# A change to a kernel

A Trainium2 kernel in Tile for eight cores. Each change is traced through the code before it is run; then its result is given, and at the end why.

## The inputs

From the reference program:

~~~python
kernel_name = 'mk_xattn_seq_d2_seqx_r2_cbe095'
~~~

The reference program's inputs, by name, type and shape, before any split over the cores:

~~~text
x: bfloat16 [4, 1024, 512]
ctx_1024: bfloat16 [4, 64, 512]
fside_Bx16xSxS2_0: bfloat16 [4, 16, 1024, 64]
L0_xattn_wq: bfloat16 [512, 1024]
L0_xattn_bq: bfloat16 [1024]
L0_xattn_wk: bfloat16 [512, 1024]
L0_xattn_bk: bfloat16 [1024]
L0_xattn_wv: bfloat16 [512, 1024]
L0_xattn_bv: bfloat16 [1024]
L0_xattn_wo: bfloat16 [1024, 512]
L0_xattn_bo: bfloat16 [512]
L0_xattn_ln_g: bfloat16 [512]
L0_xattn_ln_b: bfloat16 [512]
L1_xattn_ln1_g: bfloat16 [512]
L1_xattn_ln1_b: bfloat16 [512]
L1_xattn_ln2_g: bfloat16 [512]
L1_xattn_ln2_b: bfloat16 [512]
L1_xattn_ln3_g: bfloat16 [512]
L1_xattn_ln3_b: bfloat16 [512]
L1_xattn_a1_wq: bfloat16 [512, 512]
L1_xattn_a1_wk: bfloat16 [512, 512]
L1_xattn_a1_wv: bfloat16 [512, 512]
L1_xattn_a1_wo: bfloat16 [512, 512]
L1_xattn_a1_bo: bfloat16 [512]
L1_xattn_a2_wq: bfloat16 [512, 512]
L1_xattn_a2_wk: bfloat16 [512, 512]
L1_xattn_a2_wv: bfloat16 [512, 512]
L1_xattn_a2_wo: bfloat16 [512, 512]
L1_xattn_a2_bo: bfloat16 [512]
L1_xattn_ff_w1: bfloat16 [512, 4096]
L1_xattn_ff_b1: bfloat16 [4096]
L1_xattn_ff_w2: bfloat16 [2048, 512]
L1_xattn_ff_b2: bfloat16 [512]
L1_xattn_d_q1: bfloat16 [1]
L1_xattn_d_k1: bfloat16 [1]
L1_xattn_d_v1: bfloat16 [1]
L1_xattn_d_w1: bfloat16 [1]
L1_xattn_d_q2: bfloat16 [1]
L1_xattn_d_k2: bfloat16 [1]
L1_xattn_d_v2: bfloat16 [1]
L1_xattn_d_w2: bfloat16 [1]
~~~

## The kernel

This version passes the check below.

~~~python
import ml_dtypes
import numpy as np
import concourse.bass as bass
import concourse.tile as tile
from concourse import mybir
from concourse.libnrt import (
    TRN2_NUM_CORES_PER_NODE,
    PhysicalAddress,
    get_dma_mask_from_physical,
    logical_to_physical_core_id,
)
A = mybir.ActivationFunctionType
O = mybir.AluOpType
D = mybir.dt
X = mybir.AxisListType.X
BF = D.bfloat16
F16 = D.float16
F32 = D.float32
I16 = D.int16
NODE = TRN2_NUM_CORES_PER_NODE
SCALE = 32 ** -0.5
SAFE = 80.0
QK_MAX = 32 * 128 * 128
IDENT, IDENT2, NEG, HOT, INDK, IND16 = 0, 128, 256, 384, 448, 450
NCON = 1474
def input_shard_spec():
    bt = ("core_a", "core_b")
    return {
        "x": (bt, "hbm", None),
        "ctx_1024": (bt, None, None),
        "fside_Bx16xSxS2_0": (bt, None, "hbm", None),
    }
def _phys(logical, odd):
    return logical_to_physical_core_id(logical, odd, trn_type="TRN2")
def _consts():
    c = np.zeros((128, NCON), np.float32)
    c[:, 0:128] = np.eye(128)
    c[:, 128:256] = 2 * np.eye(128)
    c[:, 256:384] = -np.eye(128)
    for b in range(2):
        for m in range(32):
            c[:, HOT + 32 * b + m] = 1.0 if m % 2 == b else 0.0
    for p in range(128):
        c[p, INDK + p // 64] = 1.0
    for h in range(16):
        c[h, IND16 + 64 * h:IND16 + 64 * h + 64] = 1.0
    return c.astype(ml_dtypes.bfloat16)
def kernel(tc: tile.TileContext, ins: dict, outs: list) -> None:
    nc = tc.nc
    V, S, T, G = nc.vector, nc.scalar, nc.tensor, nc.gpsimd
    L0 = {k[9:]: v for k, v in ins.items() if k.startswith("L0_xattn_")}
    L1 = {k[9:]: v for k, v in ins.items() if k.startswith("L1_xattn_")}
    groups = [list(range(8))]
    ctab = nc.inline_tensor(_consts())
    ET = mybir.EngineType
    with (
        tc.sbuf_pool(name="cst", bufs=1) as cst,
        tc.sbuf_pool(name="act", bufs=1) as act,
        tc.sbuf_pool(name="wk", bufs=4) as wk,
        tc.sbuf_pool(name="ep", bufs=1) as ep,
        tc.tile_pool(name="dr", bufs=4, space=bass.MemoryType.DRAM) as dr,
        tc.psum_pool(name="psS", bufs=2) as psS,
        tc.psum_pool(name="psM", bufs=1) as psM,
        tc.psum_pool(name="psA", bufs=2) as psA,
    ):
        turn = [0]
        def mtile(shape, dt=F32, bank=None):
            if bank is None:
                bank = turn[0]
                turn[0] ^= 1
            return psM.tile(shape, dt, tag=f"m{bank}", name=f"m{bank}")
        def atile(shape, dt=F32):
            return psA.tile(shape, dt, tag="a", name="a")
        def stile(shape, dt=F32):
            return psS.tile(shape, dt, tag="s", name="s")
        l0p = tc.sbuf_pool(name="l0w", bufs=1)
        l0w = l0p.__enter__()
        def load(out, in_):
            nc.sync.dma_start(out=out, in_=in_)
        def load_w(pool, ap, kt, n, name):
            t = big[name] if name in big else pool.tile([128, kt, n], BF, name=name)
            load(t[:], ap[:, :].rearrange("(k p) n -> p k n", p=128))
            return t
        vrow0 = cst.tile([24, 128], BF, name="vrow0")
        vrow1 = cst.tile([56, 128], BF, name="vrow1")
        def load_vec(dst, r0, ap, n):
            load(dst[r0:r0 + n, :], ap[:].rearrange("(r e) -> r e", e=128))
        big = {}
        for nm, shp in (("wq0", [128, 4, 1024]), ("wk0", [128, 4, 1024]), ("bias", [128, 16, 4, 64]),
                        ("wv0", [128, 4, 1024]), ("wo0", [128, 8, 512]), ("q0", [128, 8, 512]), ("xT", [128, 4, 512])):
            big[nm] = l0w.tile(shp, BF, name=nm) if nm == "xT" else ep.tile(shp, BF, name=nm, tag="E", bufs=6)
        x_sb = l0w.tile([128, 4, 512], BF, name="x_sb")
        con = cst.tile([128, NCON], BF, name="con")
        ctx_sb = l0w.tile([64, 512], BF, name="ctx_sb")
        load(con[:, 0:450], ctab[:, 0:450])
        load(x_sb[:], ins["x"][0].rearrange("(p t) d -> p t d", t=4))
        load_vec(vrow0, 0, L0["bq"], 8)
        load_vec(vrow0, 8, L0["bk"], 8)
        load_vec(vrow0, 16, L0["bv"], 8)
        load(ctx_sb[:], ins["ctx_1024"][0])
        wq0 = load_w(l0w, L0["wq"], 4, 1024, "wq0")
        dlr = cst.tile([1, 8], BF, name="dlr")
        dkeys = ["d_q1", "d_k1", "d_v1", "d_w1", "d_q2", "d_k2", "d_v2", "d_w2"]
        def load_d(i):
            load(dlr[0:1, i:i + 1], L1[dkeys[i]][:].unsqueeze(0))
        wk0 = load_w(l0w, L0["wk"], 4, 1024, "wk0")
        load_d(0)
        bias = big["bias"]
        fs = ins["fside_Bx16xSxS2_0"][0].rearrange("h (p t) k -> p h t k", t=4)
        for hh in range(2):
            load(bias[:, 8 * hh:8 * hh + 8], fs[:, 8 * hh:8 * hh + 8])
            load_d(1 + hh)
        load(con[:, 450:], ctab[:, 450:])
        load_d(3)
        rows = cst.tile([128, 512], BF, name="rows")
        ones = cst.tile([128, 128], BF, name="ones")
        V.memset(ones[:], 1.0)
        brow = [(ones[32 * i:32 * i + 1, :], rows[32 * i:32 * i + 1, :]) for i in range(4)]
        def load_row(i, ap):
            load(rows[32 * i:32 * i + 1, :], ap[:].unsqueeze(0))
        wv0 = load_w(l0w, L0["wv"], 4, 1024, "wv0")
        load_row(0, L0["bo"])
        load_d(4)
        wo0 = load_w(l0w, L0["wo"], 8, 512, "wo0")
        load_d(5)
        gb0 = l0w.tile([128, 2, 512], BF, name="gb0")
        load(gb0[:, 0, :], L0["ln_g"][:].partition_broadcast(128))
        load(gb0[:, 1, :], L0["ln_b"][:].partition_broadcast(128))
        load_d(6)
        load_d(7)
        w1k = load_w(l0w, L1["a1_wk"], 4, 512, "w1k")
        load_vec(vrow1, 0, L1["ln1_g"], 4)
        load_vec(vrow1, 4, L1["ln1_b"], 4)
        w1v = load_w(l0w, L1["a1_wv"], 4, 512, "w1v")
        load_vec(vrow1, 8, L1["ln2_g"], 4)
        load_vec(vrow1, 12, L1["ln2_b"], 4)
        w1q = load_w(l0w, L1["a1_wq"], 4, 512, "w1q")
        load_vec(vrow1, 16, L1["ln3_g"], 4)
        load_vec(vrow1, 20, L1["ln3_b"], 4)
        w2k = load_w(l0w, L1["a2_wk"], 4, 512, "w2k")
        load_vec(vrow1, 24, L1["ff_b1"], 32)
        load_row(1, L1["a1_bo"])
        load_row(2, L1["a2_bo"])
        load_row(3, L1["ff_b2"])
        w2v = load_w(l0w, L1["a2_wv"], 4, 512, "w2v")
        w2o = load_w(l0w, L1["a2_wo"], 4, 512, "w2o")
        w2q = load_w(act, L1["a2_wq"], 4, 512, "w2q")
        w1o = load_w(act, L1["a1_wo"], 4, 512, "w1o")
        ident = con[:, IDENT:IDENT + 128]
        ident2 = con[:, IDENT2:IDENT2 + 128]
        negid = con[:, NEG:NEG + 128]
        indk = con[:, INDK:INDK + 2]
        ind16 = con[0:16, IND16:IND16 + 1024]
        def rstd_of(mv, eps):
            t = wk.tile([128, 8], F32, name="lnt", bufs=6)
            v, w, a = t[:, 0:1], t[:, 1:2], t[:, 3:4]
            ti = wk.tile([128, 2], D.int32, name="lni", bufs=6)
            V.tensor_scalar(v, mv[:, 1:2], eps, None, op0=O.add)
            V.tensor_scalar(w, mv[:, 1:2], -0.5, -0.5 * eps, op0=O.mult, op1=O.add)
            V.tensor_scalar(ti[:, 0:1], v.bitcast(D.int32), 1, None, op0=O.logical_shift_right)
            V.tensor_scalar(ti[:, 1:2], ti[:, 0:1], -1.0, float(0x5F3759DF), op0=O.mult, op1=O.add)
            cur = ti[:, 1:2].bitcast(F32)
            for i in range(2):
                nx = t[:, 4 + i:5 + i]
                V.scalar_tensor_tensor(a, cur, w, cur, op0=O.mult, op1=O.mult)
                V.scalar_tensor_tensor(nx, a, 1.5, cur, op0=O.add, op1=O.mult)
                cur = nx
            return cur
        def rstd_n(var, eps, n):
            t = wk.tile([128, 5, n], F32, name="lnt2", bufs=4)
            ti = wk.tile([128, 2, n], D.int32, name="lni2", bufs=4)
            v, w, a = t[:, 0], t[:, 1], t[:, 2]
            V.tensor_scalar(v, var, eps, None, op0=O.add)
            V.tensor_scalar(w, var, -0.5, -0.5 * eps, op0=O.mult, op1=O.add)
            V.tensor_scalar(ti[:, 0], v.bitcast(D.int32), 1, None, op0=O.logical_shift_right)
            V.tensor_scalar(ti[:, 1], ti[:, 0], -1.0, float(0x5F3759DF), op0=O.mult, op1=O.add)
            cur = ti[:, 1].bitcast(F32)
            for i in range(2):
                nx = t[:, 3 + i]
                V.tensor_tensor(a, cur, cur, op=O.mult)
                V.tensor_tensor(a, a, w, op=O.mult)
                V.scalar_tensor_tensor(nx, a, 1.5, cur, op0=O.add, op1=O.mult)
                cur = nx
            return cur
        def ln_stats(src, eps):
            st = wk.tile([128, 6], F32, name="st", bufs=6)
            V.bn_stats(st[:], src)
            mv = wk.tile([128, 2], F32, name="mv", bufs=6)
            V.bn_aggr(mv[:], st[:])
            return mv[:, 0:1], rstd_of(mv, eps)
        def transpose_aff(dst, src, nt, gcol, bcol, on_act=False, mt=None):
            p = (mt or mtile)([128, 4, nt, 128], BF)
            for d in range(4):
                for i in range(nt):
                    T.transpose(p[:, d, i, :], src[:, i, 128 * d:128 * d + 128], ident)
            for d in range(4):
                o, i_ = dst[:, d, 0:128 * nt], p[:, d].rearrange("p i q -> p (i q)")
                g, b = vec1[:, gcol + d:gcol + d + 1], vec1[:, bcol + d:bcol + d + 1]
                if on_act and d % 2:
                    S.activation(o, i_, A.Identity, bias=b, scale=g)
                else:
                    V.tensor_scalar(o, i_, g, b, op0=O.mult, op1=O.add)
        def quant(dst, src, i, on_act, tag="q16"):
            shp = list(src.shape)
            n = int(np.prod(shp[1:]))
            q = wk.tile([shp[0], n], I16, name="q16", tag=tag, bufs=3)
            qv = q[:] if len(shp) == 2 else q[:].rearrange("p (a b) -> p a b", a=shp[1])
            if on_act:
                S.activation(qv, src, A.Identity, scale=inv[0:shp[0], i:i + 1])
            else:
                V.tensor_scalar(qv, src, inv[0:shp[0], i:i + 1], None, op0=O.mult)
            V.tensor_scalar(dst, qv, 127.0, -128.0, op0=O.min, op1=O.max)
        def bias_row(p, i, nn=slice(0, 512), **kw):
            T.matmul(p, brow[i][0], brow[i][1][:, nn], **kw)
        xT = big["xT"]
        n1 = l0w.tile([128, 4, 512], BF, name="n1")
        V.memset(n1[:, 0, :], 0.0)
        p = stile([128, 512])
        for i in range(8):
            T.matmul(p[:], n1[:, 0, 0:128], n1[:, 0, :], start=True, stop=True)
        for t in range(4):
            p = mtile([128, 4, 128], BF)
            for d in range(4):
                T.transpose(p[:, d, :], x_sb[:, t, 128 * d:128 * d + 128], ident)
            V.tensor_copy(xT[:, :, 128 * t:128 * t + 128], p[:])
        pv = mtile([128, 24], BF)
        T.transpose(pv[:], vrow0[:], ident[0:24, 0:24])
        vec0 = cst.tile([128, 24], F32, name="vec0")
        V.tensor_copy(vec0[:], pv[:])
        bk8 = cst.tile([128, 8], F32, name="bk8")
        V.tensor_scalar(bk8[:], vec0[:, 8:16], 0.125, None, op0=O.mult)
        ctxT = cst.tile([128, 4, 64], BF, name="ctxT")
        pc = mtile([128, 4, 64], BF)
        for d in range(4):
            T.transpose(pc[:, d, :], ctx_sb[:, 128 * d:128 * d + 128], ident[0:64, 0:64])
        V.tensor_copy(ctxT[:], pc[:])
        kbd = l0w.tile([128, 8, 128], BF, name="kbd")
        vbd = l0w.tile([128, 8, 128], BF, name="vbd")
        k2bd = act.tile([128, 4, 256], BF, name="k2bd")
        v2bd = l0w.tile([128, 4, 128], BF, name="v2bd")
        Oslow = act.tile([128, 4, 512], BF, name="Oslow")
        for z in (kbd, vbd, k2bd, v2bd, Oslow):
            G.memset(z[:], 0.0)
        q0 = big["q0"]
        def l0_q(c):
            p = atile([128, 512])
            for k in range(4):
                T.matmul(p[:], wq0[:, k, 128 * c:128 * c + 128], xT[:, k, :], start=k == 0, stop=k == 3)
            S.activation(q0[:, c, :], p[:], A.Identity, bias=vec0[:, c:c + 1])
        def ctx_proj(w, nch, p):
            for c in range(nch):
                for k in range(4):
                    T.matmul(p[:, c, :], w[:, k, 128 * c:128 * c + 128], ctxT[:, k, :], start=k == 0, stop=k == 3)
            return p
        with tc.manual_schedule(engines={ET.PE}):
            for c in range(5):
                l0_q(c)
            p = ctx_proj(wk0, 8, mtile([128, 8, 64], bank=0))
            for c in range(5, 8):
                l0_q(c)
        for j in range(2):
            sl = slice(64 * j, 64 * j + 64)
            V.scalar_tensor_tensor(kbd[sl, :, sl], p[sl, :, :], 0.125,
                                   bk8[sl, :].unsqueeze(2).to_broadcast([64, 8, 64]), op0=O.mult, op1=O.add)
        VW0 = l0w.tile([128, 8, 512], BF, name="VW0")
        def l0_values():
            p = ctx_proj(wv0, 8, mtile([128, 8, 64], bank=0))
            for j in range(2):
                sl = slice(64 * j, 64 * j + 64)
                V.tensor_tensor(vbd[sl, :, sl], p[sl, :, :], vec0[sl, 16:24].unsqueeze(2).to_broadcast([64, 8, 64]),
                                op=O.add)
            for c in range(8):
                p = atile([128, 512])
                T.matmul(p[:], vbd[:, c, :], wo0[:, c, :], start=True, stop=True)
                S.copy(VW0[:, c, :], p[:])
        vec1 = cst.tile([128, 56], F32, name="vec1")
        dl = cst.tile([128, 8], F32, name="dl")
        inv = cst.tile([128, 9], F32, name="inv")
        der = cst.tile([128, 7], F32, name="der")
        unsafe = cst.tile([1, 2], D.int32, name="unsafe")
        hot = cst.tile([128, 64], BF, name="hot")
        def vectors():
            pv = mtile([128, 56], BF, bank=1)
            T.transpose(pv[:], vrow1[:], ident[0:56, 0:56])
            V.tensor_copy(vec1[:], pv[:])
        def scalars():
            pd = mtile([128, 8], bank=1)
            T.matmul(pd[:], ones[0:1, :], dlr[:], start=True, stop=True)
            V.tensor_copy(dl[:], pd[:])
            V.reciprocal(inv[:, 0:8], dl[:])
            for i in range(2):
                G.tensor_tensor(der[:, 2 * i:2 * i + 1], dl[:, 4 * i:4 * i + 1], dl[:, 4 * i + 1:4 * i + 2], op=O.mult)
                G.tensor_scalar(der[:, 2 * i:2 * i + 1], der[:, 2 * i:2 * i + 1], SCALE, None, op0=O.mult)
                G.tensor_tensor(der[:, 2 * i + 1:2 * i + 2], dl[:, 4 * i + 2:4 * i + 3],
                                dl[:, 4 * i + 3:4 * i + 4], op=O.mult)
            G.tensor_scalar(der[:, 4:5], der[:, 1:2], float(2 ** 24), None, op0=O.mult)
            flg = cst.tile([128, 5], F32, name="flg")
            G.tensor_scalar(flg[:, 2:3], dl[:, 3:4], 1 / 255.4, None, op0=O.is_ge)
            for i in range(2):
                G.tensor_tensor(flg[:, 0:1], der[:, 2 * i:2 * i + 1], der[:, 2 * i:2 * i + 1], op=O.mult)
                G.tensor_scalar(flg[:, 3 + i:4 + i], flg[:, 0:1], (SAFE / QK_MAX) ** 2, None, op0=O.is_le)
            G.tensor_tensor(flg[:, 3:4], flg[:, 3:4], flg[:, 2:3], op=O.mult)
            V.tensor_scalar(unsafe[:], flg[0:1, 3:5], -1.0, 1.0, op0=O.mult, op1=O.add)
            G.tensor_tensor(der[:, 6:7], der[:, 2:3], flg[:, 4:5], op=O.mult)
            G.tensor_tensor(der[:, 5:6], der[:, 0:1], flg[:, 3:4], op=O.mult)
            G.tensor_scalar(inv[:, 8:9], dl[:, 3:4], -1.0, flg[:, 3:4], op0=O.add, op1=O.mult)
            G.tensor_scalar(inv[:, 8:9], inv[:, 8:9], 1.0, None, op0=O.add)
            G.tensor_scalar(hot[:], con[:, HOT:HOT + 64], inv[:, 8:9], None, op0=O.mult)
        x1 = act.tile([128, 4, 512], BF, name="x1")
        kvo = [act.tile([128, 2, 1024], BF, name=f"kvo{i}") for i in range(2)]
        kvp = [act.tile([128, 2, 1024], BF, name=f"kvp{i}") for i in range(2)]
        Qbd = [act.tile([128, 4, 2, 256], BF, name=f"Qbd{i}") for i in range(2)]
        for z in Qbd:
            G.memset(z[:], 0.0)
        st0 = [{} for _ in range(4)]
        def l0_scores(t):
            s = stile([128, 16, 64])
            sf = s[:].rearrange("p h k -> p (h k)")
            for n in range(2):
                T.matmul(sf[:, 512 * n:512 * n + 512], ident2, bias[:, 8 * n:8 * n + 8, t, :], start=True, stop=False)
                for c in range(4 * n, 4 * n + 4):
                    T.matmul(sf[:, 128 * c:128 * c + 128], q0[:, c, 128 * t:128 * t + 128], kbd[:, c, :],
                             start=False, stop=c == 4 * n + 3)
            mx = wk.tile([128, 16], BF, name="mx")
            V.tensor_reduce(mx[:], s[:], axis=X, op=O.max)
            st0[t].update(s=s, sf=sf, mx=mx)
        def l0_softmax(t):
            s, sf, mx = st0[t]["s"], st0[t]["sf"], st0[t]["mx"]
            pm = mtile([16, 128], bank=1)
            T.matmul(pm[:], mx[:], negid, start=True, stop=True)
            nm = wk.tile([16, 128], BF, name="nm")
            S.copy(nm[:], pm[:])
            for n in range(2):
                T.matmul(sf[:, 512 * n:512 * n + 512], nm[:], ind16[:, 512 * n:512 * n + 512], start=False, stop=True,
                         skip_group_check=True)
            e = l0w.tile([128, 16, 64], BF, name="e0", bufs=3)
            S.activation(e[:], s[:], A.Exp)
            st0[t]["e"] = e
        def l0_sum(t):
            e = st0[t]["e"]
            sm = wk.tile([128, 16], F32, name="sm")
            V.tensor_reduce(sm[:], e[:], axis=X, op=O.add)
            rs = wk.tile([128, 16], F32, name="rs")
            V.reciprocal(rs[:], sm[:])
            pn = l0w.tile([128, 16, 64], BF, name="pn", bufs=2)
            G.tensor_tensor(pn[:], e[:], rs[:].unsqueeze(2).to_broadcast([128, 16, 64]), op=O.mult)
            st0[t]["pn"] = pn
        def l0_out(t):
            pnf = st0[t]["pn"][:].rearrange("p h k -> p (h k)")
            pt = mtile([128, 8, 128], BF, bank=0)
            for c in range(8):
                T.transpose(pt[:, c, :], pnf[:, 128 * c:128 * c + 128], ident)
            PT = l0w.tile([128, 8, 128], BF, name="PT", bufs=2)
            S.copy(PT[:], pt[:])
            p = atile([128, 512])
            T.matmul(p[:], ident, x_sb[:, t, :], start=True, stop=False)
            bias_row(p[:], 0, start=False, stop=False)
            for c in range(8):
                T.matmul(p[:], PT[:, c, :], VW0[:, c, :], start=False, stop=c == 7)
            st0[t]["p"] = p
        def l0_norm(hf):
            ts_ = (2 * hf, 2 * hf + 1)
            mv = wk.tile([128, 2, 2], F32, name="mvn", bufs=4)
            us = []
            for i, t in enumerate(ts_):
                p = st0[t]["p"]
                st = wk.tile([128, 6], F32, name="st", bufs=6)
                V.bn_stats(st[:], p[:])
                V.bn_aggr(mv[:, :, i], st[:])
                u = l0w.tile([128, 512], F32, name="u", bufs=2)
                V.scalar_tensor_tensor(u[:], p[:], mv[:, 0, i:i + 1], gb0[:, 0, :], op0=O.subtract, op1=O.mult)
                us.append(u)
            r = rstd_n(mv[:, 1, :], 1e-6, 2)
            mv = wk.tile([128, 2, 2], F32, name="mvn", bufs=4)
            for i, t in enumerate(ts_):
                V.scalar_tensor_tensor(x1[:, t, :], us[i][:], r[:, i:i + 1], gb0[:, 1, :], op0=O.mult, op1=O.add)
                st = wk.tile([128, 6], F32, name="st", bufs=6)
                V.bn_stats(st[:], x1[:, t, :])
                V.bn_aggr(mv[:, :, i], st[:])
            r = rstd_n(mv[:, 1, :], 1e-5, 2)
            for i, t in enumerate(ts_):
                V.tensor_scalar(n1[:, t, :], x1[:, t, :], mv[:, 0, i:i + 1], r[:, i:i + 1], op0=O.subtract, op1=O.mult)
        def l0_norm_t(t):
            p = st0[t]["p"]
            m, r = ln_stats(p[:], 1e-6)
            u = l0w.tile([128, 512], F32, name="u", bufs=2)
            V.scalar_tensor_tensor(u[:], p[:], m, gb0[:, 0, :], op0=O.subtract, op1=O.mult)
            V.scalar_tensor_tensor(x1[:, t, :], u[:], r, gb0[:, 1, :], op0=O.mult, op1=O.add)
            m, r = ln_stats(x1[:, t, :], 1e-5)
            V.tensor_scalar(n1[:, t, :], x1[:, t, :], m, r, op0=O.subtract, op1=O.mult)
        def proj_q(w, src, dst, i, wd, on_act, mt=None):
            n = 512 // wd
            for gp in range(4 // n):
                p = (mt or mtile)([128, n, wd])
                for gi in range(n):
                    g = n * gp + gi
                    for k in range(4):
                        T.matmul(p[:, gi, :], w[:, k, 128 * g:128 * g + 128], src[:, k, 0:wd], start=k == 0, stop=k == 3)
                quant(dst(gp), p[:].rearrange("p a b -> p (a b)"), i, on_act)
        def qkv_half(hf):
            hT = l0w.tile([128, 4, 256], BF, name="hT", bufs=2)
            transpose_aff(hT, n1[:, 2 * hf:2 * hf + 2, :], 2, 0, 4, True, mt=lambda *a: mtile(*a, bank=1))
            kv = kvo[hf]
            for gp in range(2):
                p = mtile([128, 2, 256], bank=gp)
                for gi in range(2):
                    g = 2 * gp + gi
                    for k in range(4):
                        T.matmul(p[:, gi, :], w1k[:, k, 128 * g:128 * g + 128], hT[:, k, :], start=k == 0, stop=k == 3)
                quant(kv[:, 0, 512 * gp:512 * gp + 512], p[:].rearrange("p a b -> p (a b)"), 1, True)
            for i in range(2):
                p = atile([128, 512])
                for k in range(4):
                    T.matmul(p[:], hT[:, k, 128 * i:128 * i + 128], w1v[:, k, :], start=k == 0, stop=k == 3)
                quant(kv[:, 1, 512 * i:512 * i + 512].bitcast(F16), p[:], 2, True)
            with tc.collective(replica_groups=groups, shared_outs=[kvp[hf][:]], sems=1,
                               alternate_barrier_sems=True) as cc:
                for arm in tc.SwitchCoreId([ET.Pool], n=4 * NODE):
                    odd = arm.node_id_4 & 1
                    me, peer = _phys(arm.logical, odd), _phys(arm.logical ^ 1, odd)
                    pa = PhysicalAddress.from_phys(peer)
                    mask = get_dma_mask_from_physical(me, peer)
                    assert mask == 0xFFFF
                    cc.remote_dma(kvp[hf][:].rearrange("p a b -> p (a b)"), kv[:].rearrange("p a b -> p (a b)"),
                                  remote_sem=cc.sems[0], pid=pa.pnc, routing_id=pa.rid, dma_engine_mask=mask)
                cc.wait_inc(cc.sems[0], 16, acquire=[kvp[hf][:]])
            st0[hf]["hT"] = hT
        def q_half(hf):
            for gp in range(2):
                p = mtile([128, 2, 256], bank=gp)
                for gi in range(2):
                    g = 2 * gp + gi
                    for k in range(4):
                        T.matmul(p[:, gi, :], w1q[:, k, 128 * g:128 * g + 128], st0[hf]["hT"][:, k, :],
                                 start=k == 0, stop=k == 3)
                q = wk.tile([128, 2, 256], I16, name="q16", tag="q16", bufs=3)
                S.activation(q[:], p[:], A.Identity, scale=inv[:, 0:1])
                for j in range(4):
                    sl = slice(32 * j, 32 * j + 32)
                    V.tensor_scalar(Qbd[hf][sl, 2 * gp:2 * gp + 2, j % 2, :], q[sl, :, :], 127.0, -128.0, op0=O.min, op1=O.max)
        VW2 = act.tile([128, 8, 512], BF, name="VW2")
        def cross_kv():
            k2 = l0w.tile([128, 4, 64], BF, name="k2")
            quant(k2[:], ctx_proj(w2k, 4, mtile([128, 4, 64]))[:], 5, True, tag="q16s")
            v2 = l0w.tile([128, 4, 64], BF, name="v2")
            quant(v2[:], ctx_proj(w2v, 4, mtile([128, 4, 64]))[:], 6, True, tag="q16s")
            for rb in range(4):
                sl = slice(32 * rb, 32 * rb + 32)
                G.tensor_copy(k2bd[sl, :, 64 * rb:64 * rb + 64], k2[sl, :, :])
                G.tensor_copy(v2bd[sl, :, 64 * (rb % 2):64 * (rb % 2) + 64], v2[sl, :, :])
        def cross_vo():
            for g in range(4):
                for i in range(2):
                    p = mtile([128, 512])
                    sl = slice(64 * i, 64 * i + 64)
                    T.matmul(p[:], v2bd[sl, g, :], w2o[sl, g, :], start=True, stop=True)
                    V.tensor_scalar(VW2[:, 2 * g + i, :], p[:], der[:, 3:4], None, op0=O.mult)
        class Unit:
            def __init__(u, pi, g):
                u.pi, u.g, u.t = pi, g, pieces[pi][0]
                u.fast = pi == 3 and g > 1
            def scores(u, i):
                if i == 0:
                    u.E = ep.tile([128, 8, 4, 128], BF, name="E", tag="E", bufs=6)
                s = stile([128, 2, 2, 2, 128])
                q0_ = 128 * (u.t % 2)
                for ci in range(2):
                    k0 = 256 * u.g + 128 * ci
                    for b in range(2):
                        sl = slice(64 * b, 64 * b + 64)
                        T.matmul(s[:, b, ci].rearrange("p j q -> p (j q)"), kvs[i][sl, 0, k0:k0 + 128],
                                 Qbd[u.t // 2][sl, u.g, :, q0_:q0_ + 128], start=True, stop=True)
                S.activation(u.E[:, 2 * i:2 * i + 2].rearrange("p c (b j) q -> p b c (j q)", b=2),
                             s[:].rearrange("p b c j q -> p b c (j q)"), A.Exp, scale=der[:, 5:6])
            def sums(u, i):
                if i == 0:
                    u.su = atile([128, 64])
                for c in (2 * i, 2 * i + 1):
                    for b in range(2):
                        for j in range(4):
                            T.matmul(u.su[32 * j:32 * j + 32, :], hot[:, 32 * b:32 * b + 32],
                                     u.E[:, c, j, 64 * b:64 * b + 64], start=c == 0 and b == 0, stop=c == 7 and b == 1)
            def recips(u):
                u.rb = wk.tile([128, 64], BF, name="rb", bufs=3)
                with nc.allow_low_precision(reason="the weights are rounded to integers next"):
                    V.reciprocal(u.rb[:], u.su[:])
                u.R = ffw.tile([128, 4, 128], BF, name="R", tag="R", bufs=4)
                if not u.fast:
                    rd = dr.tile([128, 64], BF, name="rd")
                    load(rd[:], u.rb[:])
                    load(u.R[:], rd[:].rearrange("(j d) q -> j (d q)", d=32)[:, 0:128].partition_broadcast(128))
            def spread(u):
                p = mtile([128, 4, 128])
                for b in range(2):
                    for j in range(4):
                        r = IDENT + 32 * j + b
                        T.matmul(p[:, j, 64 * b:64 * b + 64], con[:, r:r + 1].to_broadcast([128, 128]), u.rb[:],
                                 start=True, stop=True)
                S.copy(u.R[:], p[:])
            def weights(u):
                for cp in (3, 0, 1, 2):
                    e = u.E[:, 2 * cp:2 * cp + 2]
                    on_pool = cp == 3 and not u.fast
                    (G if on_pool else V).tensor_tensor(e.bitcast(I16), e, u.R[:].unsqueeze(1)
                                                        .to_broadcast([128, 2, 4, 128]), op=O.mult)
            def values(u, c0, c1):
                if c0 == 0:
                    u.o = atile([128, 128])
                o = u.o
                for c in range(c0, c1):
                    for j in range(4):
                        v0 = 512 * (c % 2) + 32 * (4 * u.g + j)
                        T.matmul(o[32 * j:32 * j + 32, :], kvs[c // 2][:, 1, v0:v0 + 32].bitcast(F16),
                                 u.E[:, c, j, :].bitcast(F16), start=c == 0, stop=c == 7)
                if c1 < 8:
                    return
                t0 = 128 * u.t
                V.scalar_tensor_tensor(OTs[u.pi][:, u.g, :], o[:], der[:, 4:5], Oslow[:, u.g, t0:t0 + 128],
                                       op0=O.mult, op1=O.add)
        pieces = [(0,), (1,), (2,), (3,)]
        kvs = [kvo[0], kvo[1], kvp[0], kvp[1]]
        units = [Unit(pi, g) for pi in range(4) for g in range(4)]
        order = [(units[g], i) for i in (0, 2, 1, 3) for g in range(4)]
        order += [(u, i) for u in units[4:] for i in range(4)]
        def early(k0, k1):
            for k in range(k0, k1):
                u, i = order[k]
                u.scores(i)
        l0_scores(0)
        l0_scores(1)
        l0_softmax(0)
        l0_softmax(1)
        l0_sum(0)
        l0_scores(2)
        l0_softmax(2)
        l0_values()
        l0_sum(1)
        l0_scores(3)
        l0_softmax(3)
        l0_out(0)
        l0_sum(2)
        l0_norm_t(0)
        l0_out(1)
        l0_sum(3)
        l0_norm_t(1)
        l0_out(2)
        scalars()
        vectors()
        l0_out(3)
        cross_kv()
        why = "1 - a product of comparison results is 0 or 1"
        rv = nc.values_load(unsafe[:, 0:1], min_val=0, max_val=1, skip_runtime_bounds_check_because=why)
        rv2 = nc.values_load(unsafe[:, 1:2], engines=[ET.PE, ET.Activation, ET.DVE], min_val=0, max_val=1,
                             skip_runtime_bounds_check_because=why)
        qkv_half(0)
        l0_norm_t(2)
        l0_norm_t(3)
        q_half(0)
        qkv_half(1)
        early(0, 4)
        q_half(1)
        cross_vo()
        l0p.__exit__(None, None, None)
        ffp = tc.sbuf_pool(name="ffw", bufs=1, reuse_waits="tile")
        ffw = ffp.__enter__()
        w1 = ffw.tile([128, 4, 4096], BF, name="w1")
        w2 = ffw.tile([128, 16, 512], BF, name="w2")
        OTs = [ffw.tile([128, 4, 128 * len(tl)], BF, name=f"OT{i}") for i, tl in enumerate(pieces)]
        w1v_ = L1["ff_w1"][:, :].rearrange("(k p) n -> p k n", p=128)
        w2v_ = L1["ff_w2"][:, :].rearrange("(k p) n -> p k n", p=128)
        ffloads = []
        for c in (2048, 2560, 3072, 3584, 0, 512, 1024, 1536):
            ffloads.append((w1[:, :, c:c + 512], w1v_[:, :, c:c + 512]))
        for c in range(4):
            ffloads.append((w2[:, 4 * c:4 * c + 4, :], w2v_[:, 4 * c:4 * c + 4, :]))
        UA = ffw.tile([128, 2, 16, 128], BF, name="UA")
        def self_attn_true_max():
            qz, sv = UA[:, 0].rearrange("p (t j) q -> p t j q", t=4), UA[:, 1, 0:8]
            V.memset(qz, 0.0)
            with tc.For_i(0, 4, 1) as g:
                for c in range(8):
                    V.tensor_copy(sv[:, c, :], kvs[c // 2][:, 1, bass.ds(128 * g + 512 * (c % 2), 128)])
                for hf in range(2):
                    for j in range(4):
                        sl = slice(32 * j, 32 * j + 32)
                        V.tensor_copy(qz[sl, 2 * hf:2 * hf + 2, j, :],
                                      Qbd[hf][sl, bass.ds(g, 1), j % 2, :].rearrange("p a (t q) -> p (a t) q", t=2))
                with tc.For_i(0, 4, 1) as t:
                    o = atile([128, 128])
                    for j in range(4):
                        sl = slice(32 * j, 32 * j + 32)
                        s = stile([128, 1024])
                        for cp in range(4):
                            T.matmul(s[:, 256 * cp:256 * cp + 256], qz[:, bass.ds(t, 1), j, :],
                                     kvs[cp][:, 0, bass.ds(256 * g, 256)], start=True, stop=True)
                        m = wk.tile([128, 4], F32, name="smx")
                        V.tensor_reduce(m[:, 0:1], s[:], axis=X, op=O.max)
                        V.tensor_scalar(m[:, 1:2], m[:, 0:1], der[:, 0:1], -1.0, op0=O.mult, op1=O.mult)
                        e = ffw.tile([128, 1024], BF, name="se", tag="U", bufs=3)
                        S.activation(e[:], s[:], A.Exp, scale=der[:, 0:1], bias=m[:, 1:2], accum_out=m[:, 2:3])
                        V.reciprocal(m[:, 3:4], m[:, 2:3])
                        V.tensor_tensor(m[:, 3:4], m[:, 3:4], inv[:, 3:4], op=O.mult)
                        q = e[:].bitcast(I16)
                        V.tensor_scalar(q, e[:], m[:, 3:4], 255.0, op0=O.mult, op1=O.min)
                        V.tensor_scalar(e[:], q, 0.0, None, op0=O.max)
                        pt = mtile([128, 8, 128], BF)
                        for c in range(8):
                            T.transpose(pt[:, c, :], e[:, 128 * c:128 * c + 128], ident)
                        PT = ffw.tile([128, 8, 128], F16, name="spt", tag="U", bufs=3)
                        V.tensor_copy(PT[:], pt[:])
                        for c in range(8):
                            T.matmul(o[sl, :], sv[:, c, 32 * j:32 * j + 32].bitcast(F16), PT[:, c, :],
                                     start=c == 0, stop=c == 7)
                    V.tensor_scalar(Oslow[:, bass.ds(g, 1), bass.ds(128 * t, 128)], o[:].unsqueeze(1), der[:, 1:2], None,
                                    op0=O.mult)
        def guard():
            with tc.If(rv > 0):
                self_attn_true_max()
        outv = outs[0].rearrange("b s d -> (b s) d").rearrange("(r p t) d -> p r t d", p=128, t=4)
        def finish(ps, xout, nout):
            nt = len(ps)
            mv = wk.tile([128, 2, nt], F32, name="mvn", bufs=4)
            for i in range(nt):
                S.copy(xout[:, i, :], ps[i][:])
                st = wk.tile([128, 6], F32, name="st", bufs=6)
                V.bn_stats(st[:], ps[i][:])
                V.bn_aggr(mv[:, :, i], st[:])
            r = rstd_of(mv[:, :, 0], 1e-5)
            for i in range(nt):
                V.tensor_scalar(nout[:, i, :], xout[:, i, :], mv[:, 0, i:i + 1], r,
                                op0=O.subtract, op1=O.mult)
        res = {}
        gat = []
        post = [False]
        def slots(a, b):
            return b if post[0] else a
        def front(pi):
            tl = pieces[pi]
            nt, w, OT = len(tl), 128 * len(tl), OTs[pi]
            last = pi == len(pieces) - 1
            mt = atile if last else mtile
            x2 = act.tile([128, nt, 512], BF, name="xh", tag="xh", bufs=8)
            n2 = act.tile([128, nt, 512], BF, name="nh", tag="nh", bufs=4)
            ps = []
            for i in range(nt):
                p = mt([128, 512])
                ps.append(p)
                T.matmul(p[:], ident, x1[:, tl[i], :], start=True, stop=False)
                bias_row(p[:], 1, start=False, stop=False)
                for g in range(4):
                    T.matmul(p[:], OT[:, g, 128 * i:128 * i + 128], w1o[:, g, :], start=False, stop=g == 3)
                    if g % 2 == 1 and not post[0]:
                        yield 1
            finish(ps, x2, n2)
            yield slots(4, 3)
            h2 = ffw.tile([128, 4, w], BF, name="h2", tag="h2", bufs=2)
            transpose_aff(h2, n2, nt, 8, 12, last, mt=mt)
            yield slots(2, 1)
            Q2 = ffw.tile([128, 4, w], BF, name="Q2", tag="Q2", bufs=2)
            n = 512 // w
            proj_q(w2q, h2, lambda gp: Q2[:, n * gp:n * gp + n, :].rearrange("p a b -> p (a b)"), 4, w, last, mt=mt)
            yield slots(2, 1)
            E = ffw.tile([128, 8, w], BF, name="E2", tag="U", bufs=3)
            def scores(scale, nm=None):
                for cp in range(8 // n):
                    s = mt([128, n, w])
                    for i in range(n):
                        c = n * cp + i
                        T.matmul(s[:, i, :], k2bd[:, c // 2, 128 * (c % 2):128 * (c % 2) + 128], Q2[:, c // 2, :],
                                 start=True, stop=nm is None)
                        if nm is not None:
                            T.matmul(s[:, i, :], ind16[:, 128 * c:128 * c + 128], nm, start=False, stop=True)
                    S.activation(E[:, n * cp:n * cp + n, :], s[:], A.Exp, scale=scale)
            scores(der[:, 6:7])
            with tc.If(rv2 > 0):
                mx = wk.tile([128, nt, 16], BF, name="mx2", bufs=2)
                for i in range(nt):
                    for gp in range(2):
                        s = mt([128, 8, 64])
                        sf = s[:].rearrange("p a b -> p (a b)")
                        for gi in range(2):
                            g = 2 * gp + gi
                            T.matmul(sf[:, 256 * gi:256 * gi + 256], Q2[:, g, 128 * i:128 * i + 128], k2bd[:, g, :],
                                     start=True, stop=True)
                        V.tensor_reduce(mx[:, i, 8 * gp:8 * gp + 8], s[:], axis=X, op=O.max)
                pm = mt([16, nt, 128])
                for i in range(nt):
                    T.matmul(pm[:, i, :], mx[:, i, :], negid, start=True, stop=True)
                nm = wk.tile([16, w], BF, name="nm2", bufs=2)
                V.tensor_copy(nm[:], pm[:].rearrange("p a b -> p (a b)"))
                scores(der[:, 2:3], nm[:])
            yield slots(3, 2)
            su = mt([128, nt, 16])
            for i in range(nt):
                for c in range(8):
                    T.matmul(su[:, i, 2 * c:2 * c + 2], E[:, c, 128 * i:128 * i + 128], indk, start=True, stop=True)
            rc = wk.tile([128, 16 * nt], F32, name="rc2", bufs=2)
            V.reciprocal(rc[:], su[:].rearrange("p a b -> p (a b)"))
            rb = wk.tile([128, 16 * nt], BF, name="rb2", bufs=2)
            V.tensor_scalar(rb[:], rc[:], inv[:, 7:8], None, op0=O.mult)
            yield slots(2, 1)
            pr = mt([16, nt, 128], BF)
            for i in range(nt):
                T.transpose(pr[:, i, :], rb[:, 16 * i:16 * i + 16], ident)
            r16 = wk.tile([16, w], BF, name="r16", bufs=2)
            V.tensor_copy(r16[:], pr[:].rearrange("p a b -> p (a b)"))
            yield slots(2, 1)
            for cp in range(8 // n):
                p = mt([128, n, w])
                for i in range(n):
                    c = n * cp + i
                    T.matmul(p[:, i, :], ind16[:, 128 * c:128 * c + 128], r16[:], start=True, stop=True)
                ec = E[:, n * cp:n * cp + n, :]
                V.tensor_tensor(ec.bitcast(I16), ec, p[:], op=O.mult)
                V.tensor_scalar(ec, ec.bitcast(I16), 255.0, None, op0=O.min)
                yield
            x3 = act.tile([128, nt, 512], BF, name="xh", tag="xh", bufs=8)
            n3 = act.tile([128, nt, 512], BF, name="nh", tag="nh", bufs=4)
            ps = []
            for i in range(nt):
                p = mt([128, 512])
                ps.append(p)
                T.matmul(p[:], ident, x2[:, i, :], start=True, stop=False)
                bias_row(p[:], 2, start=False, stop=False)
                for c in range(8):
                    T.matmul(p[:], E[:, c, 128 * i:128 * i + 128], VW2[:, c, :], start=False, stop=c == 7)
                    if c % 3 == 1 and not post[0]:
                        yield 1
            finish(ps, x3, n3)
            yield slots(4, 3)
            h3 = ffw.tile([128, 4, w], BF, name="h3", tag="h3", bufs=4)
            transpose_aff(h3, n3, nt, 16, 20, last, mt=mt)
            res[pi] = (x3, h3)
            yield
        def ff1(pi, off, evac):
            h3 = res[pi][1]
            for c0 in (0, 8):
                p = stile([128, 8, 128])
                for i in range(8):
                    col = off + 128 * (c0 + i)
                    for k in range(4):
                        T.matmul(p[:, i, :], w1[:, k, col:col + 128], h3[:, k, :], start=k == 0, stop=k == 3)
                    if i == 3:
                        yield
                evac(p, c0)
                yield
        def bias_dve(dst, b0):
            def evac(p, c0):
                V.tensor_tensor(dst[:, c0:c0 + 8, :], p[:], vec1[:, b0 + c0:b0 + c0 + 8].unsqueeze(2)
                                .to_broadcast([128, 8, 128]), op=O.add)
            return evac
        def bias_act(dst, b0, f):
            def evac(p, c0):
                for i in range(8):
                    c = c0 + i
                    S.activation(dst[:, c, :], p[:, i, :], f, bias=vec1[:, b0 + c:b0 + c + 1])
            return evac
        def gate(U):
            def evac(p, c0):
                for i in range(8):
                    c = c0 + i
                    V.scalar_tensor_tensor(U[:, c, :], p[:, i, :], vec1[:, 24 + c:25 + c], U[:, c, :],
                                           op0=O.add, op1=O.mult)
            return evac
        def ff2(pi, U, n0, n1, k):
            x3 = res[pi][0]
            nn = slice(n0, n1)
            p = stile([128, n1 - n0])
            T.matmul(p[:], ident, x3[:, 0, nn], start=True, stop=False)
            bias_row(p[:], 3, nn, start=False, stop=False)
            for c in range(16):
                T.matmul(p[:], U[:, c, :], w2[:, c, nn], start=False, stop=c == 15)
                if c % 4 == 3 and n1 - n0 == 512:
                    yield
            y = ffw.tile([128, n1 - n0], BF, name="y", tag="y", bufs=2)
            S.copy(y[:], p[:])
            t = pieces[pi][0]
            inc = cc.remote_dma_broadcast_einops(gat[k], y[:], remote_sem=cc.sems[k], repeat="R p f -> S p R f")
            cc.wait_inc(cc.sems[k], inc, acquire=[gat[k]])
            load(outv[:, :, t, nn], gat[k])
        def fill1():
            for pi in range(2):
                while pi not in res:
                    yield
                yield from ff1(pi, 2048, bias_dve(U4[pi][:, 0], 40))
                yield from ff1(pi, 0, bias_act(U4[pi][:, 1], 24, A.Identity))
        def fill2():
            for pi in range(2):
                u = U4[pi]
                S.activation(u[:, 0], u[:, 0], A.Gelu)
                V.tensor_tensor(u[:, 0], u[:, 0], u[:, 1], op=O.mult)
            yield from ff2(0, U4[0][:, 0], 0, 512, 0)
            for pi in (2, 3):
                while pi not in res:
                    yield
                u = U23[:, pi - 2]
                yield from ff1(pi, 2048, bias_act(u, 40, A.Gelu))
                yield from ff1(pi, 0, gate(u))
                if pi == 2:
                    yield from ff2(1, U4[1][:, 0], 0, 512, 1)
                    yield from ff2(2, U23[:, 0], 0, 512, 2)
            yield from ff2(3, U23[:, 1], 0, 256, 3)
            yield from ff2(3, U23[:, 1], 256, 512, 4)
        todo = {}
        gens = []
        def at(k, f):
            todo.setdefault(k, []).append(f)
        at(12, guard)
        for n_, f in enumerate(ffloads):
            at(17 + 3 * n_, lambda f=f: load(*f))
        for n_, u in enumerate(units):
            k = 4 * n_ + 4
            if u.pi == 0:
                k = 13 + u.g
                for i in range(4):
                    at(k + 1, lambda u=u, i=i: u.sums(i))
                kv_ = 23 + u.g
            else:
                for i in range(4):
                    at(k - 2 + i, lambda u=u, i=i: u.sums(i))
                kv_ = k + 11
            at(k + 1, u.recips)
            if u.fast:
                at(k + 2, u.spread)
                kv_ = k + (9 if u.g == 2 else 7)
            if u.g == 3:
                at(kv_ + 3, lambda u=u: gens.append([front(u.pi), 0]))
            at(kv_ - 3, u.weights)
            at(kv_, lambda u=u: u.values(0, 4))
            at(kv_ + 1, lambda u=u: u.values(4, 8))
        def pump(k=10 ** 9):
            for e in list(gens):
                if k >= e[1]:
                    try:
                        e[1] = k + (next(e[0]) or 1)
                    except StopIteration:
                        gens.remove(e)
        U4 = [UA]
        with tc.manual_schedule(engines={ET.SP, ET.PE}):
            for k in range(4, 64):
                u, i = order[k]
                u.scores(i)
                for f in todo.get(k, []):
                    f()
                pump(k)
        post[0] = True
        U4.append(ep.tile([128, 2, 16, 128], BF, name="U", tag="E", bufs=6))
        fill = fill1()
        for k in range(64, 64 + 14):
            for f in todo.get(k, []):
                f()
            pump(k)
            next(fill, None)
        U23 = ep.tile([128, 2, 16, 128], BF, name="U", tag="E", bufs=6)
        gat += [ep.tile([128, 8, 512], BF, name="ga", tag="E", bufs=6)[:] for _ in range(3)]
        gl = ep.tile([128, 2, 8, 256], BF, name="ga", tag="E", bufs=6)
        gat += [gl[:, 0], gl[:, 1]]
        with tc.collective(replica_groups=groups, shared_outs=gat, sems=5) as cc:
            k, on = 64 + 14, object()
            for fill in (fill, fill2()):
                while next(fill, on) is not on:
                    pump(k)
                    k += 1
        ffp.__exit__(None, None, None)
~~~

## The check

Each version is built for the chip and then run in the instruction-level simulator with its race detector on. The run must end, and the outputs must be finite and agree with the reference within bounds. A version can fail by a data race, a semaphore race, a deadlock, NaN or inf, wrong values, a read of memory that it has not written, or a refusal by the build. The simulator fills memory that was never written with NaN and refuses most reads of bytes that still belong to an earlier tile. Tile gives a tile its slot at its first write; tiles of one tag take their slots in the order in which the code first writes them, while other ready work may be reordered; a deadlock over slots is found when the kernel is built. The race detector takes semaphore waits and drains, with what follows from them, as order. Queue order serves between TensorE's matmuls and transposes, except in the row-tile case below; on another engine it does not order a compute instruction's write after an earlier compute instruction's read, whatever the distance. It also counts as data races, when nothing orders them, two engines on one PSUM bank and 32-partition quadrant, reads included; two matmuls from different row tiles of one tiling mode into one bank and quadrant; and two Pool instructions in which different Q7 cores both read or both write the same 16 partitions, the cores being counted from each operand's start partition. A wait on an engine's compute instruction covers its earlier compute instructions. Most reads of SBUF or PSUM bytes last written under another tensor's name are refused, padding included.

## Change 1, to the kernel above

~~~diff
--- before.py
+++ after.py
@@ -474,7 +474,7 @@
                              s[:].rearrange("p b c j q -> p b c (j q)"), A.Exp, scale=der[:, 5:6])
             def sums(u, i):
                 if i == 0:
-                    u.su = atile([128, 64])
+                    u.su = (mtile if u.pi == 0 and u.g > 1 else atile)([128, 64])
                 for c in (2 * i, 2 * i + 1):
                     for b in range(2):
                         for j in range(4):
@@ -547,12 +547,12 @@
         scalars()
         vectors()
         l0_out(3)
-        cross_kv()
         why = "1 - a product of comparison results is 0 or 1"
         rv = nc.values_load(unsafe[:, 0:1], min_val=0, max_val=1, skip_runtime_bounds_check_because=why)
         rv2 = nc.values_load(unsafe[:, 1:2], engines=[ET.PE, ET.Activation, ET.DVE], min_val=0, max_val=1,
                              skip_runtime_bounds_check_because=why)
         qkv_half(0)
+        cross_kv()
         l0_norm_t(2)
         l0_norm_t(3)
         q_half(0)
@@ -812,8 +812,8 @@
             k = 4 * n_ + 4
             if u.pi == 0:
                 k = 13 + u.g
-                for i in range(4):
-                    at(k + 1, lambda u=u, i=i: u.sums(i))
+                for n, i in enumerate((0, 2, 1, 3)):
+                    at(max(4 * n, 3) + u.g + 2, lambda u=u, i=i: u.sums(i))
                 kv_ = 23 + u.g
             else:
                 for i in range(4):
~~~

### Trace

1. Hunk 1: `Unit.sums` takes `u.su` from `mtile` (psM, tags m0/m1, one slot each) for units with pi 0 and g 2 or 3. Units with g 0 or 1 stay on `atile` (psA, tag a, two slots). Hunk 2: `cross_kv()` moves from before the two `values_load` calls to after `qkv_half(0)`. It touches two mtiles, tag q16s, k2bd and v2bd. Hunk 3: the four `sums` of each pi 0 unit move from k = 14+g to `max(4 * n, 3) + u.g + 2`, with i taken in the order 0, 2, 1, 3.

2. Hunk 2, producers. `quant(..., 5, ...)` and `quant(..., 6, ...)` read `inv`, written in `scalars()`, which still comes earlier. `w2k`, `w2v` and `ctxT` are loaded or written before. The zeroes of `k2bd` and `v2bd` come from an early `G.memset`, on the same tiles, so Tile orders the copies after them. First readers are `cross_vo()` and `front`, both later. `cross_kv()` and `cross_vo()` both precede `l0p.__exit__`.

3. Hunk 2, banks. The two mtiles of `cross_kv` use `turn`, flipping it twice, so parity is unchanged. `qkv_half(0)` names its banks explicitly or uses `atile`. Each psM tile there is evacuated by `quant` or `transpose_aff` before the next of its tag is needed. Nothing stays held; this hunk closes.

4. Hunk 3, does each sum follow its scores? `order` gives g with i=0 at k=g, i=2 at 4+g, i=1 at 8+g, i=3 at 12+g. New sums: 5+g, 6+g, 10+g, 14+g. For g=0: scores 0, 4, 8, 12 against sums 5, 6, 10, 14. For g=3: scores 3, 7, 11, 15 against sums 8, 9, 13, 17. Every E chunk is written before it is read.

5. Accumulation flags: `start=c == 0 and b == 0`, `stop=c == 7 and b == 1`. Chunks now run 0,1,4,5,2,3,6,7. The first is c=0 and the last c=7, so each quadrant j opens once and closes once. By the Trainium skill's PSUM page, `first_mm` clears the bank in the quadrants written; the four j outputs lie in four quadrants, so none clears another. The sum does not depend on the order of chunks beyond rounding.

6. Lifetime of `u.su`. `at(k + 1, u.recips)` with k=13+g stays at 14+g, appended after that key's i=3 sums. Thus su0 lives k=5..14, su1 6..15, su2 7..16, su3 8..17. Before the change all four first writes were at 14 or later, each followed at once by `recips`.

7. What else takes those tags between 5 and 17? `at(12, guard)` runs `self_attn_true_max()` inside `tc.If(rv > 0)`. It contains `o = atile([128, 128])` and `pt = mtile([128, 8, 128], BF)`. Question: is a slot of tag a free at k=12? First writes in code order are su0 (k=5), su1 (k=6), then `o` (k=12). With `bufs=2`, `o` needs the slot of su0.

8. Can su0 be released first? Its last reader is `V.reciprocal(u.rb[:], u.su[:])` in `recips`, which needs the i=3 sums of k=14. Those are TensorE matmuls. The loop stands in `tc.manual_schedule(engines={ET.SP, ET.PE})`, so PE keeps code order: the If block, with its own PE matmuls into `o`, comes before the k=14 sums. An If is one discrete unit, so the sums cannot slip into it either. `o` waits for `recips` of u0, `recips` waits for PE sums behind the If, and the If waits for `o`'s slot. That is a cycle.

9. Does a false runtime condition help? Slots are assigned when the kernel is built, whatever `rv` turns out to be, so the allocation for `o` is still demanded. The cycle does not depend on data.

10. psM at k=12: su2 and su3 are successive mtiles, so `turn` gives them different banks, and m0 and m1 are both occupied until k=16 and 17. `pt` in the guard needs one of them. This is a second cycle of the same form.

11. Other consumers: psS is separate, and `front(0)` starts at 29, after all `recips`. `values(0, 4)` of pi 0 takes `atile` from 23. These places add nothing.

12. Weighing: data order, flags and the moved `cross_kv` are sound. The slot cycle of steps 7 and 8, doubled in step 10, is fixed by the manual PE order and met at build time, ahead of any simulation. The forecast is a deadlock over PSUM slots.

Verdict before the run: it deadlocks (chance of passing: 3 in 100).

### Result

The version deadlocked.

~~~text
concourse.bass_interp.DeadlockException: Deadlock detected!
Tile m0_2363 (needed by I-2306, BassTileConditionalBlock from kernel.py::617) is waiting for a slot of tag 'm0' (without tag= or offset=, a tile's tag is its name) of pool 'psM' (bufs=1); all of that tag's slots are held by m0_2178.
If the tiles on a line above must be live at the same time, raise bufs= for their tag or give some of them another tag.
Core 0, ins I-2482, InstMatmult from kernel.py::481 deadlocked waiting for instruction I-2306, BassTileConditionalBlock from kernel.py::617 to start in instruction I-2482
Core 0, ins I-2483, InstMatmult from kernel.py::481 deadlocked waiting for instruction I-2482, InstMatmult from kernel.py::481 to start in instruction I-2483
Core 0, ins I-2484, InstMatmult from kernel.py::481 deadlocked waiting for instruction I-2482, InstMatmult from kernel.py::481 to start in instruction I-2484
Core 0, ins I-2487, InstMatmult from kernel.py::481 deadlocked waiting for instruction I-2486, InstMatmult from /op
~~~

## Trying a fix

Step 10 found it: block I-2306 (line 617) needs m0_2363 while m0_2178 holds m0 (`bufs=1`), and matmul I-2482 (line 481) waits behind the block. The message is cut after that chain. A repair must keep the guard outside every early sum's lifetime; step 7 needs the same.

~~~diff
--- before.py
+++ after.py
@@ -806,5 +806,5 @@
         def at(k, f):
             todo.setdefault(k, []).append(f)
-        at(12, guard)
+        at(18, guard)
         for n_, f in enumerate(ffloads):
             at(17 + 3 * n_, lambda f=f: load(*f))
~~~

The four early sums end with `recips` at 14 to 17. The guard is registered before the other callbacks, so at 18 it runs ahead of the `sums(0)` of unit 4 and finds tags a, m0 and m1 releasable. `Oslow` is first read at 24, so its writer still comes first. Four `mtile` calls keep the parity of `turn`, and no space is added. The remaining risk is an ordering fault from the moved `cross_kv` or the earlier sums, which the build failure hid; it looks small. Chance of passing: 86 in 100.

The patched version was refused by the build.

~~~text
(TensorTensor: I-2687)Source Kernel "test_kernel:timed_kernel"File "kernel.py",line 504 [ERROR] [NCC_EBIR028] Integer TensorTensor operation mult requires matching dtypes for all operands, got in0=bfloat16 in1=bfloat16 out=int16 - All operands of an integer TensorTensor operation on Pool must have the same dtype. Shift operations are the exception where in1 (shift amount) must be uint32.
~~~

### A second try, on top of the first

The first try's cause holds: no slot deadlock is reported, and a second fault, which that one hid, now shows. I-2687, at line 504, is the product in `Unit.weights`. For `cp == 3` of a unit that is not `fast`, `on_pool` selects `G`, and `G.tensor_tensor(e.bitcast(I16), e, ...)` multiplies two bfloat16 operands into int16. NCC_EBIR028 asks one dtype of all operands of an integer TensorTensor on Pool. Neither the change nor the first patch touches this line. A repair can keep the rounding to int16 and take the product off Pool. `V` already does the same product for `cp` 0, 1 and 2, so it serves here without a temporary or a second rounding. The other `G.tensor_tensor` lines have no integer output.

~~~diff
--- before.py
+++ after.py
@@ -501,7 +501,6 @@
                 for cp in (3, 0, 1, 2):
                     e = u.E[:, 2 * cp:2 * cp + 2]
-                    on_pool = cp == 3 and not u.fast
-                    (G if on_pool else V).tensor_tensor(e.bitcast(I16), e, u.R[:].unsqueeze(1)
-                                                        .to_broadcast([128, 2, 4, 128]), op=O.mult)
+                    V.tensor_tensor(e.bitcast(I16), e, u.R[:].unsqueeze(1)
+                                    .to_broadcast([128, 2, 4, 128]), op=O.mult)
             def values(u, c0, c1):
                 if c0 == 0:
~~~

No Pool product with an integer output remains, so NCC_EBIR028 has nothing left to refuse. The Vector form is the one already used for the other chunk pairs and for all of the `fast` units. No tile, slot or PE order changes, and `values` still waits for the same bytes. The guard stays at 18, clear of the early sums. The remaining risk is a further refusal or a race from the moved `cross_kv` that no run has reached yet. Chance of passing: 84 in 100.

The patched version passed the check.

The run confirms that the two patches together pass; the patched version was not run on a chip. They cure the slot cycle, and the refused product leaves Pool, with its Pool share given up and the guard after the early sums. The first patch ran alone and met only the refusal; the second was not run without the first. "A repair must keep the guard" is too strong: other slots would serve. The unpatched kernel passed with `(G if on_pool else V)`; no run shows why it was refused later.

## Why change 1 failed

The deciding rule comes from the check's text: a tile takes its slot at its first write. The message shows the slot still held while the holder's later accesses have not run. The holder is the `su` of g = 2: nothing but the `su` of g = 3 calls `mtile` between it and `pt`, so `turn` is back at the same bank.

Before the change, the guard at 12 preceded all sums of pi 0, at 14 or later.

The refusal after the first patch rests on the build's rule for an integer TensorTensor on Pool: all operands share one dtype, shifts excepted.

On a chip. The build stops while the instructions are being ordered, so no program exists and nothing reaches a chip.

The trace in hindsight. The forecast was right, and step 10 holds the cycle that the message prints. Steps 7 and 8 put tag a first. The recount supports that cycle too: g = 0 first writes at 5 and g = 1 at 6, their reciprocals come at 14 and 15, and `bufs=2` leaves `o` no slot at 12. The printed message names only m0, so it does not confirm tag a. In the patched version the guard stands at 18, after both pairs of accumulators. Step 11 is too wide where it says that `front(0)` at 29 comes after all `recips`: it comes after those of pi 0, at 14 to 17, while those of pi 1 stand at 21, 25, 29 and 33. The forecast does not rest on it. The trace did not foresee the later refusal of the Pool product, on a line that the change leaves alone.

To carry over. When accumulations are started earlier under a manual PE order, list for each tag the tiles whose first write precedes a conditional block and whose last reader follows it. Compare the slots left with the block's own tiles of that tag, even if its branch is rarely taken.
